# A change to a kernel

A Trainium2 kernel in Tile. Each change is traced through the code before it is run; then its result is given, and at the end why.

## The inputs

From the reference program:

~~~python
kernel_name = 'mk_gnn_preln_d1_gnn_r8_06bf6d'
_drawn_inputs = setup_inputs
def setup_inputs(seed: int=0):
    np.random.seed(seed)
    _w = jnp.asarray
    def _rec_inputs():
        import jax
        import jax.numpy as jnp
        _gk = jax.random.key(seed)
        x = -0.0003713 + 1 * jax.random.normal(jax.random.fold_in(_gk, 1), (12500, 256), jnp.float32)
        _s = jax.random.randint(jax.random.fold_in(_gk, 2), (100000,), 0, 12500, jnp.int32)
        _d = jax.random.randint(jax.random.fold_in(_gk, 3), (100000,), 0, 12500, jnp.int32)
        _loop = jnp.arange(12500, dtype=jnp.int32)
        src = jnp.concatenate([_s, _d, _loop])
        dst = jnp.concatenate([_d, _s, _loop])
        _o = jnp.argsort(dst, stable=True)
        src = src[_o]
        dst = dst[_o]
        edge_type_8 = jax.random.randint(jax.random.fold_in(_gk, 12), (212500,), 0, 8, jnp.int32)
        return (x, src, dst, edge_type_8)
    x, src, dst, edge_type_8 = _rec_inputs()
    def _L0_gnn_setup():
        import jax, jax.numpy as jnp
        import numpy as np
        N_NODES = 6250
        N_EDGES = 100000
        IN_FEAT = 256
        OUT_FEAT = 256
        NUM_RELS = 8
        ALPHA = 0.5
        key = jax.random.key(seed)
        k1, k2, k3, k4, k5, k6 = jax.random.split(key, 6)
        x = jax.random.normal(k1, (N_NODES, IN_FEAT), dtype=jnp.float32)
        edge_index = jax.random.randint(k2, (2, N_EDGES), 0, N_NODES, dtype=jnp.int64)
        edge_type = jax.random.randint(k3, (N_EDGES,), 0, NUM_RELS, dtype=jnp.int64)
        gain = float(np.sqrt(2.0))
        lim_w = gain * float(np.sqrt(6.0 / (IN_FEAT + OUT_FEAT)))
        weight = jax.random.uniform(k4, (NUM_RELS, IN_FEAT, OUT_FEAT), dtype=jnp.float32, minval=-lim_w, maxval=lim_w)
        loop_weight = jax.random.uniform(k5, (IN_FEAT, OUT_FEAT), dtype=jnp.float32, minval=-lim_w, maxval=lim_w)
        h_bias = jnp.zeros((OUT_FEAT,), dtype=jnp.float32)
        return {'edge_index': edge_index, 'x': x, 'edge_type': edge_type, 'weight': weight, 'h_bias': h_bias, 'loop_weight': loop_weight}
    _L0_gnn_all = _L0_gnn_setup()
    _L0_gnn_in = {k: v for k, v in _L0_gnn_all.items() if k in ('weight', 'h_bias', 'loop_weight')}
    del _L0_gnn_all
    return {'x': x, 'src': src, 'dst': dst, 'edge_type_8': edge_type_8, 'L0_gnn_weight': _L0_gnn_in['weight'], 'L0_gnn_h_bias': _L0_gnn_in['h_bias'], 'L0_gnn_loop_weight': _L0_gnn_in['loop_weight']}
def setup_inputs(seed=0):
    import zlib
    import numpy as np
    out = dict(_drawn_inputs(seed))
    spreads = {'L0_gnn_h_bias': (0.0, 0.31)}
    factors = {}
    for name, (base, spread) in spreads.items():
        noise = np.random.default_rng([zlib.crc32(name.encode()), seed]).standard_normal(out[name].shape)
        drawn = base * np.exp(spread * noise) if base else spread * noise
        out[name] = jnp.asarray(drawn.astype(out[name].dtype))
    for name, factor in factors.items():
        out[name] = (out[name] * factor).astype(out[name].dtype)
    return out
~~~

## The kernel

This version passes the check below. Parts that the changes do not touch are left out, as marked.

~~~python
import dataclasses
from contextlib import ExitStack
import concourse.bass as bass
import concourse.tile as tile
from concourse import mybir
from concourse.masks import make_identity, make_lower_triangular
from concourse._compat import with_exitstack
F32 = mybir.dt.float32
BF16 = mybir.dt.bfloat16
U8 = mybir.dt.uint8
I32 = mybir.dt.int32
AF = mybir.ActivationFunctionType
ALU = mybir.AluOpType
AX = mybir.AxisListType
PSUM = bass.MemoryType.PSUM
DRAM = bass.MemoryType.DRAM
SYNC_DEP = mybir.DependencyInfo(mybir.DependencyClass.Sync, mybir.DependencyReason.DATA)
DVE = mybir.EngineType.DVE
SP = mybir.EngineType.SP
ACT = mybir.EngineType.Activation
P = 128
EPS = 1e-5
# ... lines 23 to 29 stand in the diff
SHIFT = 7
LASTS = 22
PLACES = 32
TURNS = 256
NEAR = 8
WIN = 22
TAPER = 1
REACH = ((0, 13), (5, 17))
GROUP = 128
SLOTS = 6
CLEARED = 3
RING = GROUP * SLOTS
# ... lines 42 to 49 left out
CLOSE = 8
# ... lines 51 to 62 left out
PAIR = 2
# ... lines 64 to 69 left out
BATCH = 4
# ... lines 71 to 80 left out
ROOM = 5
SHARE = 1.15
OVERDUE = 24
REGS = 16
class Plan:
    def __init__(self, N, E):
        U = PAIR * P
        first = RAW * U
        self.parts = []
        if E > first:
            size = int((P * U - SPARE) * E / (E - N))
# ... lines 92 to 98 stand in the diff
        self.NT = NU * PAIR - (1 if self.EU <= P else 0)
        a = size / P if E > first else EDGES
        self.rate = N / E * a
# ... lines 102 to 108 stand in the diff
        self.starts = [0, *range(rest, N, GROUP)] if rest else list(range(0, N, GROUP))
        self.ends = self.starts[1:] + [N]
        self.NG = len(self.starts)
        self.last = [
            min([NU - 1, *(int((e + 2 - b) / a) + (g < self.NG - SOON) for a, b in self.low)])
            for g, e in enumerate(self.ends)]
        self.last[-1] = NU - 1
        self.first = [
            max(0, min(int((s - WIN - 2 - b) / a) for a, b in self.high) - 1) if s else 0
            for s in self.starts]
        self.blocks = [
            [k for k in range(1, NB)
# ... lines 121 to 128 stand in the diff
    E = src.shape[0]
    KC = D // P
    R = w.shape[2] // D
    with tc.tile_pool(name="gd", bufs=1, space=DRAM) as gd, \
            tc.tile_pool(name="gc", bufs=1) as gc, \
            tc.tile_pool(name="gs", bufs=1) as gs, \
            tc.tile_pool(name="gp", bufs=1, space=PSUM) as gp:
        hx = gd.tile([N * R, D], F32, name="hx")
        acc = gd.tile([N + P, D], F32, name="gacc")
        before = gc.tile([P, P], F32, name="before")
        make_lower_triangular(nc, before, val=1.0, diag=False)
        spare = gc.tile([P, 1], F32, name="spare")
        nc.gpsimd.iota(spare, pattern=[[0, 1]], base=N, channel_multiplier=1,
# ... lines 142 to 145 left out
        def at(a, start, n):
            return a[start : start + n] if isinstance(start, int) else a[bass.ds(start, n)]
        def nodes(d0, n):
            hr = gs.tile([P, D], F32, name="g_hr")
            nc.sync.dma_start(hr[:n], at(h32, d0, n))
            xr = gs.tile([P, D], F32, name="g_xr")
            nc.sync.dma_start(xr[:n], at(x, d0, n))
# ... lines 153 to 162 left out
            nc.sync.dma_start(at(acc, d0, n), xr[:n])
# ... lines 164 to 171 left out
            nc.sync.dma_start(
                at(hx.rearrange("(n r) d -> n r d", r=R), d0, n), hs[:n])
        def edges(e0, n):
            column = [[1, n], [1, 1]]
            c = {}
            for name, a in (("s", src), ("d", dst), ("t", etype)):
                i = gs.tile([P, 1], I32, name=f"g_{name}")
                nc.sync.dma_start(i[:n], at(a, e0, n).rearrange("(p q) -> p q", q=1))
# ... lines 180 to 182 left out
            nc.sync.dma_start(row[:n, :n], at(dst, e0, n).unsqueeze(0).to_broadcast([n, n]))
# ... lines 184 to 191 left out
            nc.vector.tensor_sub(away[:n], spare[:n], c["d"][:n])
# ... lines 193 to 209 left out
        for body, total in ((nodes, N), (edges, E)):
# ... lines 211 to 215 left out
        nc.sync.dma_start(out, acc[:N])
# ... lines 217 to 228 left out
):
    nc = tc.nc
    N, D = x.shape
    E = src.shape[0]
    R = weight.shape[0]
# ... lines 234 to 236 left out
    assert all(o + n <= WIN for o, n in REACH)
    assert KC * R * WIN <= 512
    plan = Plan(N, E)
    NT = plan.NT
    U = PAIR * P
    NU = plan.NU
    EU = plan.EU
    NB = plan.NB
    TB, SB = (R - 1).bit_length(), SHIFT
    assert R == 1 << TB and N << (TB + SB) < 1 << 24
    assert RAW <= P and RAW % REGS == 0 and WIDE - U < 1 << SB and BEFORE + EDGES < WIDE and PAIR * BEFORE <= WIDE - U
# ... lines 248 to 250 left out
    h32 = dram.tile([N, D], F32, name="h32")
    h32_bytes = h32.bitcast(U8).rearrange("n d -> (n d)").unsqueeze(0)
    const = ctx.enter_context(tc.tile_pool(name="const", bufs=1))
# ... lines 254 to 258 left out
    low = const.tile([P, NB], F32, name="low")
    high = const.tile([P, NB], F32, name="high")
    counts = const.tile([P, NB], F32, name="counts")
    line = const.tile([P, XG * GROUP], F32, name="line")
# ... lines 263 to 268 left out
    own = const.tile([P, 2], F32, name="own")
# ... lines 270 to 272 left out
    NK = -(-(N + plan.skew) // RING)
    wraps = const.tile([P, NK], F32, name="wraps")
    def row_of(u):
        return (0, u) if u < RAW else (1 + (u - RAW) // P, (u - RAW) % P)
    NARROWED = max(0, (row_of(NU - 1)[1] + 1 - TAPER) // PAIR * PAIR)
# ... lines 278 to 285 left out
    with ExitStack() as main:
# ... lines 287 to 292 left out
        small = main.enter_context(tc.tile_pool(name="small", bufs=4))
# ... lines 294 to 296 left out
        marks = main.enter_context(tc.tile_pool(name="marks", bufs=1))
        selves = main.enter_context(tc.tile_pool(name="selves", bufs=SLOTS + 1))
        types = main.enter_context(tc.tile_pool(name="types", bufs=2))
        ps_e = main.enter_context(tc.tile_pool(name="ps_e", bufs=1, space=PSUM))
        banks = [ps_e.tile([P, 512], F32, name=f"ps{i}") for i in range(BANKS)]
        ps_c = main.enter_context(tc.tile_pool(name="ps_c", bufs=1, space=PSUM))
        fixed = ps_c.tile([P, 512], F32, name="fixed")
        iota_f = fixed[:, :C]
        packed = fixed[:, C : C + WIDE].bitcast(I32)
        assert C + WIDE <= 512
        ps_d = main.enter_context(tc.tile_pool(name="ps_d", bufs=1, space=PSUM))
        pt = ps_d.tile([P, 512], F32, name="pt")
        ps_o = main.enter_context(tc.tile_pool(name="ps_o", bufs=1, space=PSUM))
        outs = [ps_o.tile([P, 2, D], F32, name=f"po{i}") for i in range(2)]
        msg, oh, offsets, kind = {}, {}, {}, {}
        firsts, stops, loops, marked, typed, gidx, col = {}, {}, {}, {}, {}, {}, {}
        added, zeroed, listed, finished = {}, {}, set(), set()
        single, fetches, stores = {}, {SP: [], ACT: []}, []
        counters = [tc.alloc_semaphore(f"rows{i}") for i in range(COUNTERS)]
        fetched, summed = {}, {}
        landings = [tc.alloc_semaphore(f"landed{i}") for i in range(LANDINGS)]
        landed = {}
        state = {"h32": None}
        runs = {}
        def in_run(kind, i, last):
            name, count = runs.get(kind, (None, 0))
            key = f"{kind}{count}"
            if last:
                if name is not None:
                    tc.declare_fence(i.ins, group=key)
                runs[kind] = (None, count + 1)
# ... lines 328 to 335 left out
        def fill_in(b):
            nat = filled_in[b] = natural()
            nat["spans"] = small.tile([P, 2], I32, name="spans")
            if b == NB - 1:
                rows_ = plan.parts[b - 1][2]
                for name in "std":
                    nc.vector.memset(nat[name][(rows_ - 1) // 64 * 64 :], N if name == "d" else 0)
                nc.vector.memset(nat["spans"][:, 1:2], N)
        def load_indices(b):
# ... lines 345 to 347 left out
            if b == 0:
                for name, a in (("s", src), ("d", dst), ("t", etype)):
                    nc.sync.dma_start(nat[name][:, :U], bass.AP(
                        tensor=a.tensor, offset=a.offset, ap=[[U, P], [1, U]]))
                return nat
            start, stop, rows_ = plan.parts[b - 1]
            half = rows_ // 2
            tail = b == NB - 1
            back = stop - (rows_ - half) * EDGES - BEFORE
            for name, a, more in (("s", src, 0), ("d", dst, 1), ("t", etype, 0)):
                for r, n, begin in ((0, half, start - BEFORE), (half, rows_ - half - tail, back)):
                    nc.sync.dma_start(nat[name][r : r + n, : WIDE + more], bass.AP(
                        tensor=a.tensor, offset=a.offset + begin, ap=[[EDGES, n], [1, WIDE + more]]))
                if tail:
                    begin = stop - EDGES - BEFORE
                    nc.sync.dma_start(
                        nat[name][rows_ - 1 : rows_, : E - begin],
                        a[begin:E].rearrange("(p q) -> p q", p=1))
# ... lines 366 to 370 left out
        def turned(got, cols, to):
# ... lines 372 to 376 left out
            return [lambda: shared(
                turn, [(2, lambda: nc.vector.tensor_copy(to(), pt[:, :U]))], wait=SETTLE)]
        def work_tile(got, name, tag, dtype=F32):
            got[name] = ep.tile(
                [P, U if tag == 3 else WIDE], dtype, tag=f"work{tag}", name=name)
            return got[name]
        def core(got, name):
            return got[name][:, BEFORE : BEFORE + EDGES]
# ... lines 385 to 390 left out
        def compacted(got, bit, bits, n):
            def step(k):
# ... lines 393 to 397 left out
            return [lambda k=k: step(k) for k in range(bits)]
        def sources(b, got):
            if b == 0:
                def copy():
                    nc.vector.tensor_copy(work_tile(got, "sf", 2)[:, :U], got["s"][:, :U])
                return [copy, *turned(
                    got, "sf", lambda: gidx.setdefault(b, idx.tile([P, U], I32, name="gidx")))]
# ... lines 405 to 407 left out
            def layout():
                start, stop, n = plan.parts[b - 1]
# ... lines 410 to 413 left out
                nc.vector.tensor_scalar(
                    steps[:, v], rank, float(EDGES - U), float(-BEFORE), op0=ALU.mult, op1=ALU.add)
                nc.vector.scalar_tensor_tensor(
                    steps[:, v], later[:, v], float((U - EDGES) * n), steps[:, v],
                    op0=ALU.mult, op1=ALU.add)
                nc.vector.tensor_scalar(
                    own[:, v], rank, float(half - 1), float(stop - start - n * EDGES),
                    op0=ALU.is_equal, op1=ALU.mult)
                nc.vector.tensor_scalar(own[:, v], own[:, v], float(EDGES), None, op0=ALU.add)
                if n < P:
                    beyond = small.tile([P, 1], F32, name="beyond")
                    nc.vector.tensor_scalar(
                        beyond, rank, float(n), float(-EDGES - 1), op0=ALU.is_ge, op1=ALU.mult)
                    nc.vector.tensor_tensor(own[:, v], own[:, v], beyond, op=ALU.add)
            def spans():
                start, stop, n = plan.parts[b - 1]
# ... lines 430 to 438 left out
                nc.vector.tensor_scalar(
                    got["again"], apart, float(n * U - (stop - start)), middle[:, v],
# ... lines 441 to 457 left out
            def unpacks():
                nc.vector.tensor_single_scalar(
                    work_tile(got, "from", 5, I32)[:, :U], packed[:, :U], TB + SB,
                    op=ALU.logical_shift_right)
                nc.vector.tensor_scalar(
                    work_tile(got, "sf", 2)[:, :U], got["from"][:, :U], 0.0, float(N - 1),
                    op0=ALU.max, op1=ALU.min)
                nc.vector.tensor_single_scalar(
                    work_tile(got, "rest", 3, I32)[:, :U], packed[:, :U], (1 << (TB + SB)) - 1,
# ... lines 467 to 469 left out
            return [rises, *([layout] if fresh else []), spans, stays, shifts, codes, packs, *compacted(got, TB, SB, WIDE), unpacks,
                    *turned(got, "sf", lambda: gidx.setdefault(b, idx.tile([P, U], I32, name="gidx"))),
                    *kept_sources(b, got)]
        def last_edges(b, got):
# ... lines 474 to 477 left out
                    work_tile(got, "same", 5)[:, :EDGES], core(got, "s"), core(got, "d"),
                    op=ALU.is_equal)
            def ends():
# ... lines 481 to 483 left out
            def ours():
                got["ends"] = small.tile([P, 1], F32, name="number")
# ... lines 486 to 501 left out
                stops[b] = small.tile([P, 1], F32, name="ends")
                nc.vector.tensor_tensor(stops[b], firsts[b], got["ends"], op=ALU.add)
# ... lines 504 to 512 left out
            def begins():
                at = work_tile(got, "at", 0, I32)[:, :LASTS]
# ... lines 515 to 524 left out
        def columns(b, got):
# ... lines 526 to 528 left out
            def bases():
                if b == 0:
                    got["first"] = got["d"][:, 0:1]
                else:
# ... lines 533 to 535 left out
                    got["first"] = small.tile([P, 1], F32, name="first")
                    nc.vector.tensor_tensor(got["first"], up, got["from_"], op=ALU.add)
                got["base"] = small.tile([P, 1], F32, name="base")
                nc.vector.tensor_scalar(
                    got["base"], got["first"], low[:, b : b + 1], high[:, b : b + 1],
                    op0=ALU.max, op1=ALU.min)
            def plain():
                nc.vector.tensor_scalar(
                    work_tile(got, "col", 2)[:, :U], got["d"][:, :U], got["base"], None,
# ... lines 545 to 555 left out
            def plain_typed():
                nc.vector.scalar_tensor_tensor(
                    got["col"][:, :U], got["col"][:, :U], float(R), got["t"][:, :U],
# ... lines 559 to 564 left out
            def plain_sum():
                nc.vector.memset(counts[:, b : b + 1], 0.0)
                nc.vector.tensor_reduce(
                    counts[:RAW, b : b + 1], got["there"][:RAW, :U], AX.X, ALU.add)
            def offs():
                off = small.tile([P, 1], F32, name="off")
                nc.vector.tensor_tensor(off, got["from_"], got["base"], op=ALU.subtract)
                got["add"] = small.tile([P, PAIR], F32, name="add")
                for i, (_, o, _) in enumerate(halves):
# ... lines 574 to 577 left out
            def fits():
                fit = got["fit"] = small.tile([P, 1], F32, name="fit")
                nc.vector.scalar_tensor_tensor(
                    core(got, "stay"), line[:, :EDGES], got["own"], core(got, "stay"),
                    op0=ALU.is_lt, op1=ALU.mult, accum_out=fit)
                nc.vector.tensor_scalar(
                    fit, fit, got["ends"], got["own"], op0=ALU.add, op1=ALU.is_equal)
                far = small.tile([P, 4], F32, name="far")
                checks = [(got["again"], 0, U)]
                nc.vector.tensor_tensor(far[:, 0:1], got["first"], got["base"], op=ALU.subtract)
# ... lines 588 to 591 left out
                checks += [(far[:, i : i + 1], least, greatest) for i, least, greatest in (
                    (0, 0, WIN), (1, -NEAR, WIN), (2, 0, WIDE - U), (3, 0, WIDE - U))]
# ... lines 594 to 598 left out
            def there():
                nc.vector.tensor_scalar(
                    work_tile(got, "there", 1)[:, :U], line[:, :U], got["again"], None, op0=ALU.is_ge)
            def moved():
                work_tile(got, "col", 2)
                for i, (h, _, _) in enumerate(halves):
                    nc.vector.tensor_scalar(
                        got["col"][:, h], got["rest"][:, h], got["add"][:, i : i + 1], 0.0,
                        op0=ALU.add, op1=ALU.max)
            def to():
                for i, (h, _, n) in enumerate(halves):
# ... lines 610 to 614 left out
            def final():
                nc.vector.tensor_tensor(
                    got["col"][:, :U], got["col"][:, :U], got["there"][:, :U], op=ALU.mult)
            def valid():
                got["valid"] = small.tile([P, 1], F32, name="valid")
                nc.vector.scalar_tensor_tensor(
                    got["there"][:, :U], got["col"][:, :U], 0.0, got["there"][:, :U],
                    op0=ALU.is_gt, op1=ALU.mult, accum_out=got["valid"])
            def all_():
                nc.vector.scalar_tensor_tensor(
                    got["valid"], got["ends"], float(LASTS), got["valid"], op0=ALU.min, op1=ALU.add)
                nc.vector.tensor_tensor(
                    counts[:, b : b + 1], got["valid"], got["fit"], op=ALU.mult)
            if b == 0:
                return [
                    *kept_sources(b, got), bases, plain, plain_from, plain_to, plain_typed, plain_final, plain_sum, *turned(
                        got, "col", lambda: col.setdefault(b, cols.tile([P, U], F32, name="cols")))]
            return [bases, offs, fits, there, moved, to, final, valid, all_,
                    *turned(got, "col", lambda: col.setdefault(b, cols.tile([P, U], F32, name="cols")))]
# ... lines 634 to 653 left out
        def verdict(got):
# ... lines 655 to 659 left out
            def differs():
                nc.vector.tensor_scalar(flag, pt[0:1, 0:1], float(E), None, op0=ALU.not_equal)
# ... lines 662 to 666 left out
        done = {"norm": 0, "weights": False, "late": [], "tile": None, "free": 0, "step": False}
        def shared(first, then, ready=lambda: True, wait=0):
            if done["tile"] is None:
                first()
# ... lines 671 to 673 left out
            jobs.append((first, list(then), ready, done["tile"] + wait, done["step"]))
        def advance(t):
            if active:
                at, f, _ = active[0]
                if t is None and writes:
                    writes.pop(0)[2]()
                elif (t is None or at <= t) and not writes:
                    active.pop(0)
                    f()
                    if not active:
                        done["free"] = done["tile"] + ROOM
                return
            for k, (first, then, ready, at, of_step) in enumerate(jobs):
                if ready() and (t is None or max(at, done["free"]) <= t):
                    jobs.pop(k)
                    first()
                    active.extend((done["tile"] + d, f, of_step) for d, f in then)
                    return
        def step():
            while held():
                advance(None)
            done["step"] = True
            background.pop(0)[1]()
            done["step"] = False
        def held():
            return any(j[-1] for j in active) or any(j[-1] for j in jobs)
        def prepare(b):
# ... lines 701 to 706 stand in the diff
            k = min(XG, (N - d) // P)
            pieces += [(d, k, P)] if k else []
            if (N - d) // P < XG and (N - d) % P:
                pieces.append((d + k * P, 1, N - d - k * P))
        def rows_of(a, i):
            d, k, n = pieces[i]
            return a[d : d + k * n].rearrange("(k p) d -> p k d", p=n)
        bunch = []
        def moments(rows_, n, then, begun=None):
            if not bunch:
                bunch.append(small.tile([P, 2 * BATCH, 6], F32, name="stats") if begun is None else begun)
# ... lines 718 to 721 left out
            for row in rows_:
# ... lines 723 to 725 left out
                bunch.append(([row], n, None))
            bunch.append(([], n, then))
        def moments_by_scalar(stats, rows_, first):
            n = len(rows_)
            slots = stats[:, first : first + n, :]
            nc.vector.memset(slots, 0.0)
            for k, row in enumerate(rows_):
                nc.scalar.activation(
                    unused, row, AF.Identity, scale=1.0 / D, accum_out=slots[:, k, 1:2])
            for k, row in enumerate(rows_):
# ... lines 736 to 739 left out
        def close():
            if not bunch:
                return []
            stats, parts = bunch[0], bunch[1:]
            bunch.clear()
            rows_ = [(row, n) for r, n, _ in parts for row in r]
# ... lines 746 to 758 left out
            def after():
# ... lines 760 to 762 left out
                for j, (row, n) in enumerate(rows_):
                    nc.scalar.activation(
                        row, row, AF.Relu, bias=shift[:n, j : j + 1], scale=rstd[:n, j : j + 1])
                for _, _, then in parts:
# ... lines 767 to 770 left out
        def load_rows(i):
            if i < len(pieces):
                _, k, n = pieces[i]
                j = i % STAGED - ROWS
                if j < 0:
                    xts[i] = rowp.tile([P, XG, D], F32, tag="rows", name="xt")
                else:
                    xts[i] = w.rearrange("p c (a k d) -> p (c a) k d", k=XG, d=D)[:, j, :, :]
                nc.sync.dma_start(xts[i][:n, :k, :], rows_of(x, i))
        def norm_rows(i):
            d, k, n = pieces[i]
            xt = xts.pop(i)
            def rest():
# ... lines 784 to 786 left out
            moments([xt[:n, j, :] for j in range(k)], n, rest)
# ... lines 788 to 793 left out
        def filled(t):
            _, half, _ = place_of(t)
            return min(P, EU - half * P) if t // PAIR == NU - 1 and NB > 1 else P
        def single_rows(t):
            return ((t == NT - 1 or in_turn(t) and t + 2 * NEAR < NT)
                    and state["h32"] is not None and t // QUAD * QUAD >= state["h32"] + LATE + AHEAD)
        def begin_fetch(t):
# ... lines 801 to 803 left out
            for r, n, name in SOURCES:
                engine = SP if name == "SP" else ACT
                fetches[engine].append((
                    done["tile"] + HOLD,
                    lambda r=r, n=n, engine=engine: load_sources(t, r, n, engine)))
        def gather(t):
# ... lines 810 to 817 left out
            if single_rows(t) and t not in fetched and t - done["tile"] >= FAR:
# ... lines 819 to 821 left out
            at = i * P + u
            n = filled(t)
            of = direct[:, i : i + 1] if t < PAIR else gidx[b][:, at : at + 1]
# ... lines 825 to 835 left out
        def goal(t):
            lead = max(NEXT, AHEAD - max(0, t - NARROW) // SLOPE)
            lead = min(lead, max(CLOSE, (NT - t) // ENDING))
            return min(t + lead + 1, STARTED + STEEP * (t // PAIR * PAIR))
        def load_sources(t, r0, count, engine):
            b, _, u = place_of(t)
            _, vals = nc.values_load_multi_w_load_instructions(
                single[b][u : u + 1, r0 : r0 + count], engines=[engine],
                min_val=0, max_val=(N - 1) * D * 4,
# ... lines 845 to 847 left out
            def fetch_row(i, v):
# ... lines 849 to 853 left out
                if i == 0 and k >= COUNTERS:
                    tc.add_manual_dep(
                        j.ins, summed[k - COUNTERS], SYNC_DEP, reason="counter is at rest")
            for i, v in reversed(list(enumerate(vals))):
                fetches[engine].insert(0, (0, lambda i=i, v=v: fetch_row(i, v)))
        def fetch(n):
            for list_ in fetches.values():
                for _ in range(n):
                    if list_ and list_[0][0] <= done["tile"]:
# ... lines 863 to 880 left out
        def load_offsets(u0):
            n = min(REGS, NU - u0)
            b, q = row_of(u0)
            _, vals = nc.values_load_multi_w_load_instructions(
                place[b][0:1, q : q + n], engines=[DVE], min_val=0, max_val=RING - 1,
                skip_runtime_bounds_check_because="clamped to the ring where it is computed")
            for i, v in enumerate(vals):
                offsets[u0 + i] = v
        def edge_sums(at):
            final = NT % PAIR == 0 and at >= NT - PAIR and NT - 1 in fetched
            t = 2 * NT - PAIR - 1 - at if final else at
            m, o = msg.pop(t), oh.pop(t)
            if at % PAIR == 0:
# ... lines 894 to 896 left out
            i = at % PAIR
            b, half, _ = place_of(t)
            first, width = (R * n for n in reach_of(t))
            end = at == NT - 1 or i == PAIR - 1
            free = added.get(t // PAIR - BANKS)
# ... lines 902 to 910 left out
            for c in range(KC):
                j = nc.tensor.matmul(
                    ps[:, c, first : first + width], m[:used, c * P : (c + 1) * P], o[:used, :width],
# ... lines 914 to 920 left out
                else:
                    in_run("sums", j, (end or final) and (c == KC - 1 or at == NT - 1))
# ... lines 923 to 931 left out
        def add_sums(u, ps):
            empty = []
            for g in range(1, plan.NG):
                if plan.first[g] == u:
                    while plan.first[g] and (g, "slot") not in zeroed:
                        advance(None)
                    empty += [zeroed.pop(k) for k in [k for k in zeroed if k[0] == g]]
            at = offsets.pop(u)
            ps = ps.rearrange("p c (d r) -> p c r d", r=R)
            for c in [slice(0, KC)] if u < NU - 1 else [slice(c, c + 1) for c in range(KC)]:
                a = acc[:, c, :, bass.ds(at, WIN)]
# ... lines 943 to 945 left out
                added[u] = added[u, c.start] = i.ins
                for j in empty:
                    tc.add_manual_dep(i.ins, j.name, SYNC_DEP, reason="columns are empty")
        def slot(g):
            return (plan.starts[g] + plan.skew) % RING, plan.ends[g] - plan.starts[g]
        def clear(g):
# ... lines 952 to 954 left out
            zeroed[g, "slot"] = i.ins
        def turn_nodes(g, pool):
            n = plan.ends[g] - plan.starts[g]
            pst = pt[:, : KC * P].rearrange("p (c d) -> p c d", c=KC)
            def turn():
                rows_ = got["h", g // XG][:, g % XG, :]
# ... lines 961 to 967 left out
        def begin(g):
            s0, n = slot(g)
            q = g // XG
            o = plan.starts[g] - plan.starts[XG * q]
            turn, keep, pst = turn_nodes(g, selves)
            def own(r):
                of = typed[q][:, o : o + n].unsqueeze(1).to_broadcast([P, KC, n])
                i = nc.vector.scalar_tensor_tensor(
                    acc[:, :, r, s0 : s0 + n], of, float(r + 1), pst[:, :, :n],
                    op0=ALU.is_equal, op1=ALU.mult)
                in_run("own", i, r == R - 1)
                if r == R - 1:
                    zeroed[g, "slot"] = i.ins
            def write():
# ... lines 982 to 988 stand in the diff
            for k, b in enumerate(plan.blocks[q]):
                m = marks.tile([P, 2, XG * GROUP], BF16, tag=f"mark{k}", name="mark")
                for i, edge in enumerate((firsts[b], stops[b])):
                    in_run("marks", nc.vector.tensor_scalar(
                        m[:, i, :], line, edge, float(-plan.starts[XG * q]),
                        op0=ALU.subtract, op1=ALU.is_ge), b == plan.blocks[q][-1] and i == 1)
                marked[q].append((b, m))
        def find_types(q):
            def find():
                parts = [(b, m, i) for b, m in marked.pop(q) for i in range(2)]
                for b, m, i in parts:
                    in_run("types", nc.tensor.matmul(
                        pt[: PLACES + LASTS], loops[b][:, i, :], m[:, i, :],
                        start=(b, m, i) == parts[0], stop=(b, m, i) == parts[-1]),
                        (b, m, i) == parts[-1])
            def kinds_of():
                of = marks.tile([P, 2, XG * GROUP], BF16, tag="mark0", name="of")
                nc.vector.tensor_tensor(
                    of[:LASTS, 0, :].rearrange("p (h n) -> p h n", n=TURNS),
                    pt[PLACES : PLACES + LASTS, :].rearrange("p (h n) -> p h n", n=TURNS),
                    line[PLACES : PLACES + LASTS, :TURNS].unsqueeze(1).to_broadcast(
                        [LASTS, XG * GROUP // TURNS, TURNS]), op=ALU.is_equal)
                nc.vector.tensor_tensor(
                    of[:LASTS, 1, :], of[:LASTS, 0, :], pt[:LASTS, :], op=ALU.mult)
                marked[q] = of[:LASTS, 1, :]
            shared(find, [(2, kinds_of)])
            def spread():
                nc.tensor.matmul(pt, ones_b[:LASTS], marked.pop(q), start=True, stop=True)
            def types_of():
                typed[q] = types.tile([P, XG * GROUP], BF16, name="types")
                nc.vector.tensor_copy(typed[q], pt)
            shared(spread, [(1, types_of)], lambda: q in marked, wait=SETTLE)
        got = {}
        def shorts(q):
            return int(plan.ends[XG * q] - plan.starts[XG * q] < P)
        def load_groups(name, table, q):
            if XG * q >= plan.NG:
                return
            groups = list(range(XG * q, min(plan.NG, XG * (q + 1))))
            rows_ = got[name, q] = rowp.tile([P, XG, D], F32, tag="rows", name=f"{name}r")
            short = shorts(q)
            for g in groups[:short]:
                n = plan.ends[g] - plan.starts[g]
                nc.sync.dma_start(rows_[:n, g % XG, :], table[plan.starts[g] : plan.ends[g]])
            if groups[short:]:
                nc.sync.dma_start(
                    rows_[:, short : len(groups), :],
                    table[plan.starts[groups[short]] : plan.ends[groups[-1]]].rearrange(
                        "(k p) d -> p k d", p=P))
        def group_ahead(g):
            q, k = divmod(g, XG)
            def load(q):
                load_groups("x", x, q)
                if q < plan.typed:
                    load_groups("h", h32, q)
# ... lines 1044 to 1050 stand in the diff
                work.append((0.4, turned_nodes))
            if k == XG - 2:
                work.append((0.0, lambda: load(q + 1)))
            return work
        def wrap(g):
            i = nc.vector.tensor_add(
                acc[:, :, :, 0:WIN], acc[:, :, :, 0:WIN], acc[:, :, :, RING : RING + WIN])
            tc.add_manual_dep(i.ins, added[plan.last[g - 1]].name, SYNC_DEP, reason="sums complete")
            nc.vector.memset(acc[:, :, :, RING : RING + WIN], 0.0)
        def behind(i):
            tc.add_manual_dep(i.ins, latest["unit"], SYNC_DEP, reason="behind the last edges")
        def group_work(g):
            d0 = plan.starts[g]
            s0, n = slot(g)
            first_dep = set()
            final = plan.NG - 1 if plan.NG > SLOTS + 1 else None
            def biased(g):
                q, k = divmod(g, XG)
                n = plan.ends[g] - plan.starts[g]
                rows_ = got["x", q]
                nc.vector.tensor_add(rows_[:n, k, :], rows_[:n, k, :], outs[g % 2][:n, 1, :])
            def product(r, c, g=g):
                n = plan.ends[g] - plan.starts[g]
                if (r, c) == (R, 0):
                    while g == final and final - 2 not in finished:
                        late.pop(0)[1]()
                    got["out", g] = outs[g % 2][:, 0, :]
                if r == R:
                    while ("self", g) not in got:
                        advance(None)
# ... lines 1081 to 1087 left out
                if (r, c) == (R, 0) and g < 2:
                    tc.add_manual_dep(i.ins, done["bias"], SYNC_DEP, reason="one engine at a time")
                if r < R and c not in first_dep:
                    first_dep.update(range(KC) if g != final else [c])
                    of = added[plan.last[g]] if g != final else added[plan.last[g], c]
                    tc.add_manual_dep(i.ins, of.name, SYNC_DEP, reason="sums complete")
            def finish():
                finished.add(g)
                q, k = divmod(g, XG)
# ... lines 1097 to 1100 left out
                if final is not None and g != final and done["tile"] >= NT - HELD:
                    alone = rows_[:n, k, :]
                    stores.append((NT, lambda: nc.sync.dma_start(out[d0 : d0 + n], alone)))
                elif XG * (q + 2) >= plan.NG:
                    alone = rows_[:n, k, :]
                    stores.append((done["tile"] + STORE, lambda: nc.sync.dma_start(out[d0 : d0 + n], alone)))
                elif n < P:
                    nc.sync.dma_start(out[d0 : d0 + n], rows_[:n, k, :])
                elif k == XG - 1:
                    first = plan.starts[XG * q + shorts(q)]
                    to, of = out[first : d0 + n].rearrange("(k p) d -> p k d", p=P), rows_[:, shorts(q) :, :]
                    stores.append((done["tile"] + STORE, lambda: nc.sync.dma_start(to, of)))
                b = g + SLOTS
                q, k = divmod(b, XG)
                if b == XG * plan.typed:
# ... lines 1116 to 1124 stand in the diff
                        load_groups("h", h32, q + 1)
                    if k == XG - 2 and q >= plan.typed:
                        mark(q + 1)
                    if k == XG - 1 and q >= plan.typed:
                        find_types(q + 1)
            def last():
                done["late"].append((done["tile"] + REST, finish))
            def sooner(g):
                return final is not None and g > final - LOOPS
            if sooner(g + PAIR) and g + PAIR <= final:
                ended = finish
                def finish():
                    ended()
                    now = done["tile"]
                    for c in range(KC):
                        queue.append((now, now, 0.55, lambda c=c: product(R, c, g + PAIR)))
            work = []
            for r in ([] if sooner(g) else [R]) + list(range(R)):
                for c in range(KC):
                    work.append((0.55, lambda r=r, c=c: product(r, c)))
            if g == final:
                work = [(0.55, lambda r=r, c=c: product(r, c)) for c in range(KC) for r in range(R)]
            work.append((0.0, last))
            if final is not None and g == final - 1:
                work.append((0.0, lambda: biased(final)))
            return work
        with tc.manual_schedule():
            load = prepare(0)
            direct = const.tile([P, PAIR], I32, name="direct")
            with nc.allow_non_contiguous_dma(reason="one unit's indices, a column a tile"):
                nc.scalar.dma_start(direct, src[:U].rearrange("(i p) -> p i", p=P))
# ... lines 1156 to 1159 left out
            iota_i = marks.tile([P, XG * GROUP], I32, tag="mark0", name="iota_i")
            nc.gpsimd.iota(iota_i, pattern=[[1, XG * GROUP]], base=0, channel_multiplier=0)
            tid = small.tile([P, NB], I32, name="tid")
            nc.gpsimd.iota(tid[:, 0:1], pattern=[[0, 1]], base=0, channel_multiplier=1)
            nc.gpsimd.iota(tid[:, 1:], pattern=[[P, NB - 1]], base=RAW, channel_multiplier=1)
# ... lines 1165 to 1178 left out
            for bound, lines in ((low, plan.low), (high, plan.high)):
                whole = small.tile([P, NB], I32, name="whole")
                f = small.tile([P, NB], F32, name="bound_f")
                nc.vector.tensor_scalar(f, tid, *lines[0], op0=ALU.mult, op1=ALU.add)
                for a, b in lines[1:]:
# ... lines 1184 to 1186 left out
                nc.vector.tensor_scalar(
                    whole, f, 0.0, float(max(0, N - WIN)), op0=ALU.max, op1=ALU.min)
# ... lines 1189 to 1197 left out
            for i, (o, n) in enumerate(REACH):
# ... lines 1199 to 1213 left out
            for g in range(min(CLEARED, plan.NG)):
                clear(g)
            background += [(4 * (g - CLEARED), lambda g=g: clear(g))
                           for g in range(CLEARED, min(SLOTS, plan.NG))]
            def load_weights():
                bias_in = got["bias"] = rowp.tile([P, XG, D], F32, tag="rows", name="biasr")[:, 0, :]
# ... lines 1220 to 1226 left out
            def scale_weights():
                for o in outs:
                    i = nc.vector.tensor_copy(o[:, 1, :], got["bias"])
                done["bias"] = i.ins.name
# ... lines 1231 to 1233 left out
                done["weights"] = True
            def norms_end(t):
                state["h32"] = t + AHEAD
                load_weights()
                background.append((t + 6, scale_weights))
                background.sort(key=lambda a: a[0])
            def blocks_ahead(t):
                for b in range(1, NB):
                    if b == NB - 1 > 1 and t == PAIR * (RAW + P * (b - 1)) - PREP - SOONER:
                        fill_in(b)
                    if t == max(0, PAIR * (RAW + P * (b - 1)) - PREP):
                        for k, f in enumerate(prepare(b) if b > 1 else ahead):
                            if b > 1 or k:
                                background.append((t + ((LOADED if b > 1 else EARLY) + k if k else 0), f))
# ... lines 1248 to 1251 left out
            def batch(t, n=BATCH):
                done["scaled"] = t + n
# ... lines 1254 to 1263 left out
            def issue(t):
# ... lines 1265 to 1268 left out
                while queue and (budget > 0 and t >= queue[0][0] or t >= queue[0][1]):
# ... lines 1270 to 1274 left out
            late = done["late"]
            next_group = 0
            load_offsets(0)
            done["norm"] = FIRST
            for t in range(0, 2 * BATCH, BATCH):
                after += batch(t)
                while len(after) > 1:
# ... lines 1282 to 1284 left out
            for t in range(NT):
                done["tile"] = t
                if t + FAR >= gathered and single_rows(t + FAR):
                    begin_fetch(t + FAR)
                while gathered < min(NT, goal(t)):
                    gather(gathered)
                    gathered += 1
                while t < NT - HELD and stores and stores[0][0] <= t:
# ... lines 1293 to 1299 left out
                if t % BATCH == BATCH - 1:
                    if done["norm"] < len(pieces):
                        after = batch(t + 1 + BATCH)
                    elif done["scaled"] <= t + 1 + 2 * BATCH:
                        after = batch(done["scaled"], 2 * BATCH)
                        after.append(lambda t=done["scaled"]: begin_batch(t))
                elif done["norm"] < len(pieces):
                    for i in range(1 if NT > 400 else 20):
                        if done["norm"] < len(pieces):
                            norm_rows(done["norm"])
                            done["norm"] += 1
                            if t % BATCH % 2 or NT <= 400 or done["norm"] == len(pieces):
                                after += close()
                    if NT <= 400:
                        for f in after:
                            f()
                        after = []
                    if done["norm"] == len(pieces):
                        for f in after:
                            f()
                        after = []
                        norms_end(t)
# ... lines 1322 to 1329 stand in the diff
                    credit -= 0.83
                advance(t)
                while writes and credit > 0:
                    _, cost, f = writes.pop(0)
                    credit -= cost
                    f()
                if active:
                    advance(t)
                if not active:
                    advance(t)
                while (background and background[0][0] <= t and not held()
                       and (credit > 0 or background[0][0] <= t - OVERDUE)):
                    step()
# ... lines 1343 to 1345 left out
                if t % PAIR == PAIR - 1 or t == NT - 1:
                    waiting.append((t // PAIR, ps))
                while waiting and (len(waiting) > LAG or t >= NT - SOON * PAIR):
                    u, ps = waiting.pop(0)
                    add_sums(u, ps)
                    while (next_group < plan.NG and plan.last[next_group] <= u
                           and (done["weights"] or (NT <= 400 and done["norm"] == len(pieces)))):
                        g = next_group
                        while background and NT <= 400:
                            step()
                        until = PAIR * (plan.first[g + SLOTS] - 3) - REST if g + SLOTS < plan.NG else NT - 1
                        ready = t + max(0, min(DELAY, NT - 1 - t - 2 * DELAY))
                        if g >= plan.NG - SOON:
                            ready = t + (g < plan.NG - 1)
                        until = max(ready, min(until, ready + int(GROUP / plan.rate * PAIR)))
                        if g >= plan.NG - SOON:
                            until = min(until, ready + DELAY)
                        if g + 1 < plan.NG and (g + 1) % SLOTS == 0:
# ... lines 1364 to 1366 left out
                        if g + 1 < plan.NG:
                            work[-8:-8] = group_ahead(g + 1)
                        for c, f in work:
                            queue.append((ready, until, c, f))
# ... lines 1371 to 1373 left out
            while background:
                step()
            while held():
                advance(None)
            while stores:
                behind(stores.pop(0)[1]())
            state["general"] = nc.values_load(flag[0:1, 0:1], min_val=0, max_val=1)
            while queue or late:
# ... lines 1382 to 1385 left out
                while stores:
# ... lines 1387 to 1390 left out
def kernel(**inputs):
# ... lines 1392 to 1398 left out
    for name in _INS:
        a = _np.ascontiguousarray(inputs[name])
        arrays[f"in_{name}_dram"] = a
        args.append(nc.dram_tensor(f"in_{name}_dram", a.shape, _mybir.dt.from_np(a.dtype), kind="ExternalInput").ap())
    shape = tuple(inputs["x"].shape)
    args.append(nc.dram_tensor("out_0_dram", shape, _mybir.dt.float32, kind="ExternalOutput").ap())
# ... lines 1405 to 1408 left out
~~~

## The check

Each version is built for the chip and then run in the instruction-level simulator with its race detector on. The run must end, and the outputs must be finite and agree with the reference within bounds. A version can fail by a data race, a semaphore race, a deadlock, NaN or inf, wrong values, a read of memory that it has not written, or a refusal by the build. The simulator fills memory that was never written with NaN and refuses most reads of bytes that still belong to an earlier tile. Tile gives a tile its slot at its first write; tiles of one tag take their slots in the order in which the code first writes them, while other ready work may be reordered; a deadlock over slots is found when the kernel is built.

## Change 1, to the kernel above

~~~diff
--- before.py
+++ after.py
@@ -23,7 +23,7 @@
 ALPHA = 0.5
 XG = 4
 EDGES = 272
-RAW = 80
+RAW = 64
 SPARE = 42
 BEFORE = 32
 WIDE = 336
@@ -92,7 +92,9 @@
             whole = -(-(E - first) // size) - 1
             self.parts = [(first + k * size, first + (k + 1) * size, P) for k in range(whole)]
             at = first + whole * size
-            self.parts.append((at, E, -(-int((E - at) * (E - N) / E + SPARE) // U)))
+            rest, spare = (E - at) * (E - N) / E, SPARE * ((E - at) / size) ** 0.5
+            self.parts.append((at, E, -(-int(rest + spare) // U)))
+            assert spare - 1 <= self.parts[-1][2] * U - rest <= U - spare
         self.NU = NU = RAW + sum(n for _, _, n in self.parts) if E > first else -(-E // U)
         self.EU = U if E > first else E - (NU - 1) * U
         self.NB = NB = 1 + len(self.parts)
@@ -102,7 +104,8 @@
         s = 6.5 * (E / 4) ** 0.5 + EDGES
         lines = [(U, 0), (a, first - RAW * a)]
         last = (1.05 * a, 1.05 * (first - RAW * a) - 0.05 * E - 0.8 * EDGES + s)
-        self.low = [(a * N / E, (b - s) * N / E) for a, b in [*lines, last]]
+        begin = (0.95 * a, 0.95 * (first - RAW * a) - 0.8 * EDGES + s)
+        self.low = [(a * N / E, (b - s) * N / E) for a, b in [*lines, last, begin]]
         self.high = [(a * N / E, (b + s) * N / E) for a, b in lines]
         rest = N % GROUP if N > GROUP else 0
         self.skew = GROUP - rest if rest else 0
@@ -121,8 +124,11 @@
              if max(a * (RAW + P * (k - 1)) + b for a, b in self.low) <= e + NEAR
              and max(a * min(NU - 1, RAW + P * k - 1) + b for a, b in self.high) + WIN + LASTS + 2 >= s]
             for s, e in zip(self.starts[::XG], self.starts[XG::XG] + [N])]
-        self.typed = min([q for q, b in enumerate(self.blocks) if b], default=len(self.blocks))
-        assert XG * self.typed >= SLOTS
+        reach = max(a * RAW + b for a, b in self.low)
+        self.own = min([g for g, e in enumerate(self.ends) if reach <= e + NEAR], default=self.NG)
+        self.typed = -(-self.own // XG)
+        assert self.own >= SLOTS or self.NG <= SLOTS
+        assert not any(self.blocks[: self.own // XG])
 def general_path(tc, x, src, dst, etype, bias, out, h32, w, wl, ident):
     nc = tc.nc
     N, D = x.shape
@@ -701,6 +707,7 @@
             got = {}
             return [
                 lambda: got.update(load_indices(b)), *sources(b, got), *last_edges(b, got),
+                *([begin_mixed] if b == 1 and plan.own < XG * plan.typed else []),
                 *columns(b, got), *places(b, got), *(verdict(got) if b == NB - 1 else [])]
         pieces = []
         for d in range(0, N, XG * P):
@@ -982,7 +989,15 @@
                 for r in range(R):
                     writes.append((g, 0.42, lambda r=r: own(r)))
             shared(turn, [(2, write), (2, keep)], lambda: q in typed)
+        def begin_mixed():
+            done["step"] = False
+            mark(plan.typed - 1)
+            find_types(plan.typed - 1)
+            for g in range(plan.own, XG * plan.typed):
+                begin(g)
         def mark(q):
+            while marked:
+                advance(None)
             while any(b not in listed for b in plan.blocks[q]):
                 step()
             marked[q] = []
@@ -1044,7 +1059,7 @@
             work = []
             if g == 0:
                 work.append((0.0, lambda: load(0)))
-            if q < plan.typed:
+            if g < plan.own:
                 def turned_nodes():
                     turn, keep, _ = turn_nodes(g, early)
                     shared(turn, [(2, keep)])
@@ -1116,9 +1131,9 @@
                     mark(q)
                     find_types(q)
                 if b < plan.NG:
-                    if q < plan.typed:
+                    if b < plan.own:
                         clear(b)
-                    else:
+                    elif q >= plan.typed:
                         begin(b)
                 if q + 1 >= plan.typed and XG * (q + 1) < plan.NG:
                     if k == max(XG // 4, SLOTS - XG * q):
@@ -1322,8 +1337,8 @@
                 if t % QUAD == 2 and t + LEAD + QUAD - 2 < NT:
                     onehots(t + LEAD + QUAD - 2)
                     credit -= 0.89
-                if t % (PAIR * REGS) == 0 and t // PAIR + REGS < NU:
-                    load_offsets(t // PAIR + REGS)
+                if (t + PAIR * CLOSE) % (PAIR * REGS) == PAIR * CLOSE // 2 and t // PAIR + CLOSE // 2 < NU:
+                    load_offsets(t // PAIR + CLOSE // 2)
                 ps = edge_sums(t)
                 while late and late[0][0] <= t:
                     late.pop(0)[1]()
~~~

### Trace

1. Hunks in order.
- `RAW` 80 to 64: moves `first`, `parts`, NU, NT and block 1's first unit.
- Last part's row count: scaled `spare`, new assert; touches NU and `rows_` in `fill_in` and `load_indices`.
- `plan.low` gains the line `begin`: touches `last`, `blocks` and the `low` tile.
- New `plan.own`; `typed` derives from it; two asserts.
- `prepare(1)` gains `begin_mixed`.
- `begin_mixed` and a loop in `mark`: touch `marked`, tag `mark0`, `pt`, `types`, `selves`, `acc`.
- `group_ahead` and `finish` test `plan.own` per group.
- `load_offsets` cadence: touches `offsets`, DVE registers, `place[b]`.

2. Plan. U=256, first=16384, size=int(32726·1.0625)=34771. `whole`=ceil(196116/34771)−1=5, at=190239, E−at=22261. rest=20951.5, spare=42·√0.640=33.6, rows=ceil(20985/256)=82. The assert reads 32.6 ≤ 20992−20951.5=40.5 ≤ 222.4 and holds. NU=64+640+82=786, NT=1572, NB=7. The slack of 40 is about one standard deviation of the self-loop count (√(22261·0.059)≈36). An overflow feeds the `fits` check on `got["again"]` and the flag; no failure follows from the printed lines. `RAW % REGS == 0` holds for 64. In `fill_in`, (82−1)//64·64=64 is a legal start partition.

3. `reach`. a=271.65, s=6.5·230.5+272=1770, first−RAW·a=−1001.5, N/E=1/17. At u=64 the first two lines give (16384−1770)/17=859.6. `last` is far lower. `begin` gives (16516−951.4−217.6)/17=902.8. So reach=902.8. With rest=84, ends are 84, 212, …, 852 (g=6), 980 (g=7). 860<902.8≤988, so own=7 and typed=2. `own >= SLOTS` holds. `blocks[0]` needs 902.8 ≤ 468+8, which is false, so it is empty and the second assert holds. `blocks[1]` (e=980) holds block 1; block 2 starts near node 2970. Since 7 < 8, `begin_mixed` is active and runs `begin(7)` only.

4. Is `begin` a valid lower bound? At u=64 it gives 903 against an expected node 16384/17=964, a margin of 61 nodes against a spread of about 7. `last[0]`: the RAW line gives int((86+104)/15.06)=12; `begin` gives int((86+68.8)/15.18)=10, plus the `SOON` term. Node 84 lies near edge 1430, unit 5, so the sums of group 0 are complete by unit 10. `last[6]`=int(922.8/15.18)=60(+1), while node 852 ends near unit 56.6. Self-loop edges are removed from unit 64 on, where nodes exceed 903. Group 7 (852..979) therefore needs `begin`, and groups up to 6 do not.

5. Group 7's slot. `slot(7)`=(852+44)%768=128, n=128, the slot of group 1 (84+44=128). `begin(7)` queues `own`, which overwrites `acc[:, :, r, s0 : s0 + n]`. In the passing code this overwrite came from `finish` of group b−SLOTS, after that group's products. Now `finish(1)` has b=7, q=1: `b < plan.own` is false and `q >= plan.typed` is false, so it does nothing for slot 128. The overwrite is tied to `prepare(1)` alone. Does it come after group 1's products?

6. Timing of `begin_mixed`. `prepare(1)` starts at `max(0, PAIR*RAW − PREP)` = max(0, 128−PREP); its steps sit at t+EARLY+k. `begin_mixed` follows 35 steps of `sources` and `last_edges`. PREP and EARLY are left out. Group 1 is released only when `plan.last[1] <= u` (about unit 19, t≈40) and `done["weights"]` is set. That comes 6 or more tiles after `norms_end`. There are 26 pieces (24 full, then 12288 with k=1, then 84 rows), at no more than 3 norms per 4 tiles, less FIRST: t≈30 to 40. Then `DELAY` and `REST` apply. So `begin_mixed` and group 1's products may fall in overlapping ranges of t.

7. What delays `own(7)`? The job waits for `q in typed`. `turn` reads `got["h", g // XG]`, that is `got["h", 1]`. That entry is made by `load(q + 1)` in `group_ahead(2)` (`k == XG - 2`), which is inserted at `work[-8:-8]` of group 1's work. If the turn runs before that, `got["h", 1]` raises a KeyError at build. If it runs after, at most eight of group 1's items remain in `queue`, while `write` comes two tiles later and is rationed by `credit`. With 0.55 per product and the budget left out, the tail products probably issue first, though no printed line forces it. In `manual_schedule` an early `own` would be ordered by Tile but would destroy sums still unread.

8. Forced order the other way. `held()` covers only `of_step` jobs, and `begin_mixed` sets `done["step"] = False`, so its jobs do not block `step`. `add_sums` at `plan.first[7]` spins on `(g, "slot") not in zeroed`. first[7]: (852−24−104)/15.06=48 and (852−24−45.2)/15.98=48.98, so 47, t≈95. If `begin_mixed` has not run by then, `advance(None)` finds nothing and the trace loops for ever, since this loop never calls `step`. Block 1's `gidx` is needed by `gather(128)`, which leads t by up to AHEAD. `places(1)` follows `begin_mixed` in the list and is needed at t=120 (step 10). The window for `begin_mixed` is thus about t=55 to 90, and EARLY, which is not in the diff, decides whether it falls there.

9. `mark`. `while marked: advance(None)` ends once `spread` pops `marked[q]`; `kinds_of` refills it before `spread` is ready, so it drains. In `begin_mixed`, `while any(b not in listed ...): step()` needs block 1 listed; `last_edges` precedes it, and the line that adds to `listed` is left out. If `places` were the writer, the nested `step` would pop the following steps and still end. `finish(2)` has b=8=XG·typed and calls `mark(2)` after group 1 is done; the new loop keeps tag `mark0` from being rewritten before `of` is consumed. `types` has 2 buffers for `typed[1]` and `typed[2]`. `selves` has 7 buffers; group 7's tile is held until `finish(7)` alongside groups 8 to 12 at most, six in all. `group_ahead(7)` no longer turns it, and `keep` in `begin` supplies `("self", 7)`.

10. Offsets. (t+16)%32==8 gives t=24, 56, 88, 120, … and u0=t//2+4=16, 32, 48, 64. `load_offsets(0)` covers units 0 to 15. The last is u0=784 at t=1560, n=2. Every further multiple of 16 is loaded eight tiles before that unit's first tile. Rows q..q+15 stay within one block, because 64 and 128 are multiples of 16. Live registers drop. The load for u0=64 moves from the old rule's t=96 to t=120, giving `place[1]` more time.

11. Weighing. Steps 2 to 4, 9 and 10 close by arithmetic. No fault is certain. The possible ones, in order of meeting: a KeyError on `got["h", 1]` if `begin_mixed` runs before group 1's tail; an overwrite of slot 128 ahead of group 1's last products; an endless trace at unit 47. All depend on PREP, EARLY and DELAY, which are left out. The riskiest new access is `own` on `acc[..., 128:256]`. It is bounded from below by `rows_ = got["h", g // XG]`, which exists only late in group 1's work, and from above by the loop in `add_sums`. The forecast is a pass, with real doubt on timing.

Verdict before the run: it passes the check (chance of passing: 57 in 100).

### Result

The version deadlocked.

~~~text
DeadlockException: Deadlock detected!
Tile of_2158 (needed by I-2159, InstTensorTensor from kernel.py::1021) is waiting for a slot of tag 'mark0' of pool 'marks' (bufs=1); all of that tag's slots are held by mark_2137.
If the tiles on a line above must be live at the same time, raise bufs= for their tag or give some of them another tag.
  line 1420, in kernel: with _tile.TileContext(nc) as tc:
~~~

## Trying a fix

The message has `of_2158`, made by `kinds_of` and first written by I-2159, waiting for the one `mark0` slot, held by `mark_2137`. Step 9 took `while marked: advance(None)` for a full drain. It is not: `find` calls `marked.pop(q)`, and `kinds_of` refills the entry only two tiles later. The added loop in `mark` can leave in that gap. The next `mark` then writes `mark0`; its reader `find` comes after the earlier `kinds_of`, which wants the slot. The calls `mark(1)` in `begin_mixed` and `mark(2)` in `finish(2)` likely met so. The entry must therefore stay in `marked` from `mark` to `spread`; keeping it in `find` needs no new flag. The drain also precedes the `listed` loop; as a precaution it moves below.

~~~diff
--- before.py
+++ after.py
@@ -997,8 +997,8 @@
                 begin(g)
         def mark(q):
+            while any(b not in listed for b in plan.blocks[q]):
+                step()
             while marked:
                 advance(None)
-            while any(b not in listed for b in plan.blocks[q]):
-                step()
             marked[q] = []
             for k, b in enumerate(plan.blocks[q]):
@@ -1011,5 +1011,5 @@
         def find_types(q):
             def find():
-                parts = [(b, m, i) for b, m in marked.pop(q) for i in range(2)]
+                parts = [(b, m, i) for b, m in marked[q] for i in range(2)]
                 for b, m, i in parts:
                     in_run("types", nc.tensor.matmul(
~~~

The loop now ends only after `spread` has consumed `of`, so no mark takes `mark0` between `find` and `kinds_of`. `spread` cannot run early: its job stands behind `find`, and `advance` serves the active `kinds_of` before any job. No tile or byte is added. Remaining risks are an endless drain if a mark has no queued `find_types`, and the timing of `own(7)` against group 1's products. Both look unlikely, though left-out constants decide them. Chance of passing: 77 in 100.

The patched version passed the check.

The passing run confirms that the two edits close the deadlock for the check. Neither hunk was tested alone, so the moved drain is not proven, and the patched version was not run on a chip. The pair `mark(1)` and `mark(2)` remains a guess over left-out lines. "Only two tiles later" is the planned delay `(2, kinds_of)`; an `advance(None)` can run it sooner. The longer drain gives up some spacing of queued jobs. It would not end if a mark had no `find_types` queued.

## Why change 1 failed

The deciding rule stands under "The check", and the message shows it at work: a one-buffer tag is handed over in the order of first writes in the code. The holder leaves only after its last reader, here a `find` that stands later in the code and also overwrites `pt`, which `kinds_of` still has to read.

In the passing kernel the first `mark` had no predecessor, and each later `mark` came at least two `finish` calls after the previous `find_types`.

On a chip. The build stops while the instructions are being ordered, so no program exists and nothing reaches a chip.

The trace in hindsight. Step 9 reached the lines and closed them wrongly: it took `marked` to stay non-empty until `spread`. The printed `marked.pop(q)` in `find` and the delay in `(2, kinds_of)` show the gap. Step 6 placed `begin_mixed` near group 1's products, and step 9 named `mark(2)` in `finish(2)`, one group later, but left the order of the two to the loop. Step 11's claim that step 9 closes "by arithmetic" is false.

The counts NU=786, own=7, typed=2, slot 128 and first[7]=47 hold on recount. The standard deviation of about 36 in step 2 does not. `_loop` gives every node exactly one self-loop, so, apart from the few drawn edges whose two ends are equal, the self-loop count of the last part varies only with where its first edge falls among the nodes, by about 8. The slack of 40 is about five deviations, not one. Block 2 starts at edge 51155, so near node 3009 and not 2970 as step 3 has it; `blocks[1]` is the same either way.

The three faults ranked in step 11 (KeyError on `got["h", 1]`, early overwrite of slot 128, endless trace) rest on lines that the patched version keeps; none stopped its run.

To carry over. When a change adds a caller of a multi-stage job whose stages share a one-buffer tag, and guards it with a loop on a container, list every pop and refill of that container. Check that the loop cannot exit between two stages that both need the slot.
